# A change to a kernel

A Trainium2 kernel in raw Bass. Each change is traced through the code before it is run; then its result is given, and at the end why.

## The inputs

The reference program's inputs, by name, type and shape:

~~~text
x: float32 [2, 1024, 256]
ctx_1024: float32 [2, 77, 256]
mask_Bx1xS2_if1: int32 [2, 1, 77]
L0_attn_w_attn: float32 [256, 768]
L0_attn_b_attn: float32 [768]
L0_attn_w_proj: float32 [256, 256]
L0_attn_b_proj: float32 [256]
L0_xattn_Wq: float32 [256, 256]
L0_xattn_bq: float32 [256]
L0_xattn_Wk: float32 [256, 256]
L0_xattn_bk: float32 [256]
L0_xattn_Wv: float32 [256, 256]
L0_xattn_bv: float32 [256]
L0_xattn_Wo: float32 [256, 256]
L0_xattn_bo: float32 [256]
L0_ffn_centroids: float32 [8, 256]
L0_ffn_ln_g: float32 [8, 256]
L0_ffn_ln_b: float32 [8, 256]
L0_ffn_w1: float32 [8, 1024, 256]
L0_ffn_b1: float32 [8, 1024]
L0_ffn_w2: float32 [8, 256, 1024]
L0_ffn_b2: float32 [8, 256]
L1_attn_W_qkv: float32 [256, 3072]
L1_attn_b_qkv: float32 [3072]
L1_attn_W_out: float32 [1024, 256]
L1_attn_b_out: float32 [256]
L1_xattn_w_q: float32 [256, 256]
L1_xattn_b_q: float32 [256]
L1_xattn_w_k: float32 [256, 256]
L1_xattn_b_k: float32 [256]
L1_xattn_w_v: float32 [256, 256]
L1_xattn_b_v: float32 [256]
L1_xattn_w_o: float32 [256, 256]
L1_xattn_b_o: float32 [256]
L1_ffn_ln1_w: float32 [256]
L1_ffn_ln2_w: float32 [256]
L1_ffn_wq: float32 [256, 256]
L1_ffn_wk: float32 [256, 256]
L1_ffn_wv: float32 [256, 256]
L1_ffn_wo: float32 [256, 256]
L1_ffn_gate_w: float32 [8, 256]
L1_ffn_w1: float32 [8, 512, 256]
L1_ffn_w2: float32 [8, 256, 512]
L1_ffn_w3: float32 [8, 512, 256]
~~~

## The kernel

This version passes the check below. Parts that the changes do not touch are left out, as marked.

~~~python
import numpy as np
import concourse.bass as bass
from concourse import mybir
from contextlib import ExitStack
F32 = mybir.dt.float32
BF16 = mybir.dt.bfloat16
I32 = mybir.dt.int32
ALU = mybir.AluOpType
ACT = mybir.ActivationFunctionType
AX = mybir.AxisListType
B, S, D = 2, 1024, 256
T = B * S
P = 128
NT = T // P
KD = D // P
C = 256
NC = T // C
CT = C // P
SC = 77
HEADS = 16
E = 8
R = 256
# ... lines 23 to 52 left out
def wait(eng, sem, value):
    if not isinstance(value, int) or value > 0:
        eng.wait_ge(sem, value)
def zero_products(pe, G, bank, n):
    for _ in range(n):
        pe.matmul(bank, G["zerosb"][:, 0:P], G["zerosb"][:], start=True, stop=True)
class ResidualBias:
    def __init__(self, st, G, bias):
        self.X, self.bias = G["X"], bias
        self.rows, self.loaded = st.sb("bias", [P, 1, D]), st.sem("bias_loaded")
    def load(self, pool):
        pool.dma_start(self.rows[:, 0, :], self.bias.partition_broadcast(P)).then_inc(self.loaded, 16)
    def add(self, pool):
# ... lines 66 to 68 left out
class Stage:
# ... lines 70 to 78 left out
    def sb(self, name, shape, dt=F32):
        return self.ctx.enter_context(self.nc.sbuf_tensor(f"{self.name}_{name}", shape, dt))
    def ps(self, name, shape, dt=F32):
        return self.ctx.enter_context(self.nc.psum_tensor(f"{self.name}_{name}", shape, dt))
    def sem(self, name):
        self.sems.append(self.nc.alloc_semaphore(name=f"{self.name}_{name}"))
        return self.sems[-1]
    def block(self):
        return self.nc.Block()
class TokenWeights:
    def __init__(self, nc, G, tag, *, wo=None, wf=None, bf=None, fscale=None, wv=None, bv=None, gate=None, ln2=None,
                 rope=False):
        self.nc, self.G, self.tag, self.given = nc, G, tag, dict(wo=wo, wf=wf, bf=bf, fscale=fscale, wv=wv, bv=bv,
                                                                 gate=gate, ln2=ln2)
# ... lines 93 to 96 left out
    def __enter__(self):
        self.home = Stage(self.nc, self.tag + "w")
        sb, given = self.home.sb, self.given
# ... lines 100 to 104 left out
        def rows(name):
            w = given[name]
            return tile(name, [P, w.shape[0] // P, w.shape[1]], lambda t: t[:], w.rearrange("(k p) n -> p k n", p=P))
        def per_part(name):
# ... lines 109 to 125 left out
    def load(self, eng):
        for dst, src in self.loads:
            eng.dma_start(dst, src).then_inc(self.loaded, 16)
class ContextWeights:
# ... lines 130 to 133 left out
        sb, (ctxT, mask, layers) = self.home.sb, self.given
# ... lines 135 to 147 left out
    def load(self, eng):
        for dst, src in self.loads:
            eng.dma_start(dst, src).then_inc(self.loaded, 16)
def setup_stage(nc, G, x, context, weights):
    with Stage(nc, "init") as st:
        filled, shaped, done = st.sem("filled"), st.sem("shaped"), st.sem("done")
        mS = st.sb("maskS", [P, P])
        mT = st.sb("maskT", [P, P])
        counted = st.sem("counted")
# ... lines 157 to 163 stand in the diff
            def _(sp):
                context.load(sp)
                sp.dma_start(G["X"][:], x.rearrange("(t p) d -> p t d", p=P)).then_inc(G["x_loaded"], 16)
                weights.load(sp)
            @block.gpsimd
            def _(pool):
# ... lines 170 to 175 left out
                def select(t, view, pattern, base, mult, op, fill):
                    pool.affine_select(out=view, in_=view, compare_op=op, fill=fill, base=base,
                                       pattern=pattern, channel_multiplier=mult).then_inc(shaped, 1)
                select(None, G["ident"][:], [[-1, P]], 0, 1, ALU.not_equal, 1.0)
                select(None, mS[:], [[-1, P]], 0, 1, ALU.is_ge, NEG)
                select(None, mT[:], [[1, P]], 0, -1, ALU.is_ge, NEG)
                select(None, G["sel16"][:].rearrange("p (a r) -> p a r", r=32), [[-32, 4], [0, 32]], -16, 1,
# ... lines 183 to 189 stand in the diff
                dve.tensor_copy(G["identb"][:], G["ident"][:])
                dve.tensor_copy(G["maskS"][:], mS[:])
# ... lines 192 to 195 left out
                dve.memset(G["zerosb"][:], 0.0)
                for n, name in enumerate(whole_numbers):
# ... lines 198 to 204 stand in the diff
    v_parts = max(1, v_cols // 512)
    n_rows_units = CT * v_parts if v_cols else (CT if "gate" in has else 0)
# ... lines 207 to 214 left out
    with Stage(nc, tag) as st:
# ... lines 216 to 219 left out
        w_ld, n_loads = weights.loaded, weights.n
# ... lines 221 to 243 left out
        if HPG:
            vst = [st.sb(f"v{p}", [P, HPG // heads_group, CT, heads_group, hd + 1]) for p in range(2)]
        psY = [st.ps(f"psY{p}", [P, CT, D]) for p in range(2)]
        psX = [st.ps(f"psX{p}", [P, CT, KD, P]) for p in range(2)]
# ... lines 248 to 253 stand in the diff
        pu_ready, act_free, dve_free = st.sem("proj_ready"), st.sem("proj_free_act"), st.sem("proj_free_dve")
        keep_y = norm in ("ln_ln", "ln_rms")
# ... lines 256 to 261 left out
            z = xn if norm == "rms" else [st.sb(f"z{p}", [P, CT, D]) for p in range(2)]
# ... lines 263 to 301 left out
        def store_last(eng, which):
            if which == 0 and v_cols:
                eng.wait_ge(dve_free, NC * sum(dve_frees))
# ... lines 305 to 310 left out
        def all_stored(eng, last):
            for p in range(2):
                if NS:
                    eng.wait_ge(f_out[p], (NC // 2 - (last and p == LAST % 2)) * max(1, NS) * store_per_use)
                if v_cols:
                    eng.wait_ge(v_out[p], (NC // 2 - (last and p == LAST % 2)) * 16)
        with st.block() as block:
            @block.sync
            def _(sp):
                def step(front, back):
                    if front and attn is not None:
                        c, p, r = front
                        wait(sp, y_ready, c - 1)
                        sp.dma_start(ot[p][:], attn[:, c * C:(c + 1) * C].rearrange("(k p) t -> p k t", p=P)
                                     ).then_inc(o_ld[p], 16)
                    if not back:
                        for dst, src, sem in later_loads:
                            sp.dma_start(dst, src).then_inc(sem, 16)
# ... lines 329 to 335 stand in the diff
                    c, p, r = chunk(LAST)
                    sp.wait_ge(xn_ready if norm == "rms" else z_ready, NC)
                    sp.dma_start(rows_out[c * C:(c + 1) * C, :].rearrange("(t p) d -> p t d", p=P), z[p][:]
# ... lines 339 to 344 left out
            def _(pool):
                if rows_out is not None:
                    def step(front, back):
# ... lines 348 to 350 left out
                        pool.wait_ge(xn_ready if norm == "rms" else z_ready, c + 1)
# ... lines 352 to 354 left out
                    for p in range(2):
                        pool.wait_ge(z_out[p], (NC // 2 - p) * 16)
                    return
                if wide is not None:
# ... lines 359 to 368 left out
                    for b in range(2):
                        pool.wait_ge(fb_out[b], NC * NS // 2 * 16)
# ... lines 371 to 379 left out
            def _(pe):
# ... lines 381 to 387 left out
                def step(first, front, back):
                    if first and attn is not None:
                        c, p, r = first
                        if c == 0:
                            pe.wait_ge(w_ld, n_loads)
                        pe.wait_ge(o_ld[p], 16 * (r + 1))
                        wait(pe, y_free, c - 1)
                        for t in range(CT):
                            for k in range(kf):
                                mm = pe.matmul(psY[p][:, t, :], ot[p][:, k, t * P:(t + 1) * P], wo[:, k, :],
                                               start=(k == 0), stop=(k == kf - 1))
                        mm.then_inc(y_ready, 1)
                    if back:
                        c, p, r = back
                        if c == 0:
                            pe.wait_ge(w_ld, n_loads)
# ... lines 404 to 412 left out
                        for n, job in enumerate(jobs[:NU]):
# ... lines 414 to 416 left out
                            for k in range(KD):
                                if job[0] == "f":
                                    m = job[1]
                                    mm = pe.matmul(psP[slot][:, 0:C], wfs[:, k, m * P:(m + 1) * P], xT[p][:, k, :],
                                                   start=(k == 0), stop=(k == KD - 1))
                                elif v_cols:
                                    w = min(512, v_cols)
                                    _, t, v = job
                                    mm = pe.matmul(psP[slot][:, 0:w], xT[p][:, k, t * P:(t + 1) * P],
                                                   wvs[:, k, v * w:(v + 1) * w], start=(k == 0), stop=(k == KD - 1))
                                else:
                                    t = job[1]
                                    mm = pe.matmul(psP[slot][:, 0:E], xT[p][:, k, t * P:(t + 1) * P], wg[:, k, :],
# ... lines 430 to 441 left out
            def _(act):
# ... lines 443 to 451 left out
                def projections(middle):
# ... lines 453 to 455 left out
                    for s in range(NS):
# ... lines 457 to 473 left out
                        for i, u in enumerate(us):
# ... lines 475 to 478 left out
                            ins = act.activation(fo[b][:, i, :], psP[slot][:, 0:C], form, bias=bias)
                            if wide is None:
                                ins = act.activation(parts[b][:, i, 0, :], psP[slot][:, 0:C], form, bias=bias)
                            ins.then_inc(act_free, 1)
# ... lines 483 to 525 left out
            def _(dve):
# ... lines 527 to 529 left out
                if ln2s is not None:
                    dve.wait_ge(w_ld, n_loads)
                if x_loaded is not None:
                    dve.wait_ge(x_loaded, 16)
                dve.drain()
                def moments(src, rms):
                    for t in range(CT):
                        dve.bn_stats(stats[:, t, :], src(t))
                    dve.drain()
                    for t in range(CT):
                        ins = dve.bn_aggr(mv[:, t, :], stats[:, t, :])
                    if rms:
                        dve.drain()
                        dve.tensor_tensor(ms[:, :, 0:1], mv[:, :, 0:1], mv[:, :, 0:1], ALU.mult)
                        dve.drain()
                        ins = dve.tensor_tensor(ms[:, :, 1:2], ms[:, :, 0:1], mv[:, :, 1:2], ALU.add)
                    ins.then_inc(var_ready, 1)
                def inverse_root(c, q):
                    dve.wait_ge(sd_ready, c * passes + q + 1)
                    dve.reciprocal(rs[:], sd[:])
                    dve.drain()
                def row_of(c, t):
                    return resid[:, bass.ds(c * CT + t, 1), :].rearrange("p t d -> p (t d)")
                def first_moments(front):
                    c, p, r = front
                    if attn is not None:
                        rows = resid[:, bass.ds(c * CT, CT), :]
# ... lines 557 to 562 stand in the diff
                    inverse_root(c, 0)
                    wait(dve, turned, c - 1)
                    if norm == "rms":
# ... lines 566 to 568 left out
                    for t in range(CT):
                        if norm == "rms":
                            ins = dve.tensor_scalar(xn[p][:, t, :], row_of(c, t), rs[:, t, :], None, ALU.mult)
                        else:
                            ins = dve.tensor_scalar(xn[p][:, t, :], row_of(c, t), mv[:, t, 0:1], rs[:, t, :],
                                                    ALU.subtract, ALU.mult)
                    if norm == "ln":
                        ins.then_inc(xn_ready, 1)
                    elif norm == "rms":
                        dve.drain()
                        dve.tensor_tensor(xn[p][:], xn[p][:], ln2s[:].unsqueeze(1).broadcast_to([P, CT, D]), ALU.mult).then_inc(xn_ready, 1)
                    else:
                        ins.then_inc(kept_ready if norm == "ln_rms" else xn_ready, 1)
                        dve.drain()
                        moments(lambda t: xn[p][:, t, :], norm == "ln_rms")
                def normalise_again(front):
                    c, p, r = front
                    inverse_root(c, 1)
                    if norm == "ln_ln":
                        wait(dve, z_out[p], r * 16)
                        for t in range(CT):
                            ins = dve.tensor_scalar(z[p][:, t, :], xn[p][:, t, :],
                                                    mv[:, t, 0:1], rs[:, t, :], ALU.subtract, ALU.mult)
                        ins.then_inc(z_ready, 1)
                    else:
                        dve.wait_ge(y_kept, c + 1)
                        for t in range(CT):
                            ins = dve.tensor_scalar(xn[p][:, t, :], xn[p][:, t, :], rs[:, t, :], None, ALU.mult)
                        ins.then_inc(xn_ready, 1)
                def rotate(back):
                    c, p, r = back
                    if c == 0:
                        dve.wait_ge(w_ld, n_loads)
# ... lines 602 to 605 left out
                    dve.drain()
                    wait(dve, first_cast, c - 1)
                    dve.tensor_tensor(fo[p][:], straight[p][:], swapped[p][:], ALU.add).then_inc(rotated, 1)
                    dve.drain()
# ... lines 610 to 622 left out
                def values(middle):
                    c, p, r = middle
                    if c == 0:
                        dve.wait_ge(w_ld, n_loads)
# ... lines 627 to 633 left out
                    for t in range(CT):
                        for v in range(v_parts):
# ... lines 636 to 638 left out
                            if v_cols:
# ... lines 640 to 643 left out
                                if bvs is not None:
                                    dve.tensor_tensor(out, src, bvs[:, v * w:(v + 1) * w].rearrange(
                                        "p (g h r) -> p g h r", r=hd, h=heads_group), ALU.add).then_inc(dve_free, 1)
# ... lines 647 to 686 left out
        ready, stored, done = st.sem("ready"), st.sem("stored"), st.sem("done")
# ... lines 688 to 749 left out
    kt, sem = G["ctx_keys"][layer], G["ctx_loaded"][layer]
    loads = []
    for kind, parts in enumerate((CROSS_MAIN, CROSS_REST)):
# ... lines 753 to 762 left out
def cross_attention_stage(nc, G, tag, *, layer, q, o, masked, n_loads, bias, prefetch):
# ... lines 764 to 768 left out
    ROWS_K = [slice(64 * e, 64 * e + MAX_ROW) for e in range(2)]
    MAIN_K = [slice(64 * e, 64 * e + MAX_ROW + 2) for e in range(2)]
    REST_K = [slice(64 * e, 64 * e + CROSS_MAX) for e in range(2)]
    RING = 3
# ... lines 773 to 807 left out
        stored = [st.sem(f"stored{p}") for p in range(3)]
# ... lines 809 to 817 left out
        def load(eng, g, kind):
            for dst, src in loads_of(g, kind):
                eng.dma_start(dst, src).then_inc((main_ld, rest_ld)[kind][g % 4], 16)
# ... lines 821 to 1006 left out
def narrow_attention_stage(nc, G, tag, *, q, k, v, o, causal=False, bias=None, prefetch):
# ... lines 1008 to 1012 left out
    MAIN = [slice(64 * e, 64 * e + MAX_ROW) for e in range(2)]
    MAIN_MAX = [slice(64 * e, 64 * e + MAX_ROW + 2) for e in range(2)]
    RING = 4
    LAG = 3
    VC = hd + 1
# ... lines 1018 to 1022 left out
    NPER = len(periods)
# ... lines 1024 to 1042 left out
    whole = sum(cost(s) for s in stream(1))
# ... lines 1044 to 1047 left out
    CUT = NPOS
# ... lines 1049 to 1051 left out
        first = stream(g)[len(steps[0]) + 4:] if g == 0 else stream(g)[CUT:]
# ... lines 1053 to 1098 left out
        stored = [st.sem(f"stored{p}") for p in range(3)]
# ... lines 1100 to 1131 left out
                def load(g):
                    if g == 2:
                        sp.wait_ge(ones_set[1], 4)
                    wait(sp, pv_done, (g - 2) * NUG)
                    for which in range(2):
                        load_main(sp, g, which)
                    for which in range(2):
                        load_rest(sp, g, which)
# ... lines 1140 to 1391 left out
def wide_attention_stage(nc, G, tag, *, q, k, qb, kb, v, o, sums, bias, prefetch):
# ... lines 1393 to 1398 left out
    RING = QT
    NADD = 6
    added_at = (1, 1, 2, 3, 4, 4, 5, 6)
    with Stage(nc, tag) as st:
# ... lines 1403 to 1419 left out
        psR = st.ps("rows", [P, 2, 512])
# ... lines 1421 to 1434 left out
        stored = [st.sem(f"stored{w}") for w in range(2)]
        late_bias = ResidualBias(st, G, bias)
        with st.block() as block:
# ... lines 1438 to 1683 left out
            def _(dve):
# ... lines 1685 to 1687 left out
                dve.drain()
                dve.memset(G["tick"][:], 0.0).then_inc(set_up, 1)
                def maximum(piece, w, j):
                    g, p, r = piece
                    dve.wait_ge(s_ready, (2 * g + w) * ROWS + j + 1)
                    dve.tensor_reduce(mxw[:, j % 2, :, j // 2:j // 2 + 1], psR[:], AX.X, ALU.max).then_inc(s_free, 1)
                def join_maxima(piece, w):
                    dve.drain()
                    wait(dve, mt_ready, 2 * piece[0] + w)
                    dve.tensor_tensor(mx[:], mxw[:, 0], mxw[:, 1], ALU.max).then_inc(mx_ready, 1)
                def negate_max(piece, w):
# ... lines 1699 to 1704 left out
                    dve.drain()
                    dve.scalar_tensor_tensor(parts[:, 1, :], psR[0:ROWS, 0, 0:P], -1.0, parts[:, 0, :],
                                             ALU.mult, ALU.subtract).then_inc(mt_done, 1)
                def invert(u):
# ... lines 1709 to 1711 left out
                    dve.drain()
                    dve.reciprocal(inv[:], total[:]).then_inc(inv_done, 1)
                def normalize(u, w, r):
                    dve.wait_ge(rec_in, 16 * 2 * (u + 1))
                    wait(dve, stored[w], r * 16)
                    dve.wait_ge(o_copied, u + 1)
                    dve.tensor_tensor(on[w][:], osb[w][:], rec[:], ALU.mult).then_inc(o_done, 1)
# ... lines 1719 to 1749 left out
                two_halves_peeled(dve, n_groups, step)
def n_pieces(K):
# ... lines 1752 to 1758 stand in the diff
    NF = F // P
# ... lines 1760 to 1766 stand in the diff
        eq, cand, l2 = st.sb("eq", [P, NT, E]), st.sb("cand", [P, NT, E]), st.sb("l2", [P, NT, E])
        first = st.sb("first", [P, NT])
        oh = st.sb("onehot", [P, E, KN], BF16)
        before = st.sb("earlier", [P, 1 + E * KN])
        count_i, count = st.sb("count_i", [P, E], I32), st.sb("count", [P, E])
        base, delta = st.sb("base", [P, 1 + E]), st.sb("delta", [P, E])
        ge, owner, table = st.sb("ge", [P, NJ, E - 1]), st.sb("owner", [P, NJ]), st.sb("table", [1, NJ], I32)
        pos, posr = st.sb("pos", [P, E, KN]), st.sb("posr", [P, KN])
        pos_i, block_i, slot_i = (st.sb(n, [P, KN], I32) for n in ("pos_i", "block_i", "slot_i"))
        in_block = st.sb("in_block", [P, KN, NB], BF16)
        by_tile = st.sb("by_tile", [P, KN, 2, NB], BF16)
# ... lines 1778 to 1783 stand in the diff
        table_ready, blocks_ready = st.sem("table_ready"), st.sem("blocks_ready")
        tiles_ready, slots_ready = st.sem("tiles_ready"), st.sem("slots_ready")
        inverted, indices_ready = st.sem("inverted"), st.sem("indices_ready")
        xg = [st.sb(f"xg{p}", [P, RT, D]) for p in range(2)]
# ... lines 1788 to 1790 left out
        w2s = [st.sb(f"w2_{p}", [P, NF, D]) for p in range(2)]
        if affine:
            gb = [st.sb(f"gb{p}", [P, 2, KD]) for p in range(2)]
            b1s = [st.sb(f"b1_{p}", [P, NF]) for p in range(2)]
            b2s = [st.sb(f"b2_{p}", [P, RT, D]) for p in range(2)]
# ... lines 1796 to 1805 stand in the diff
        turned, xT_ready = st.sem("turned"), st.sem("xT_ready")
# ... lines 1807 to 1817 stand in the diff
                def step(front, back):
                    if not front:
# ... lines 1820 to 1826 stand in the diff
                                         ).then_inc(gb_ld[p], 16)
                    pairs = [(w1s[p], w1)] + ([(w3s[p], w3)] if w3 is not None else []) + [(w2s[p], w2)]
                    for dst, src in pairs:
                        sp.dma_start(dst[:], src[bass.ds(e, 1), :, :].rearrange("e (k p) n -> p (e k) n", p=P)
                                     ).then_inc(ld[p], 16)
# ... lines 1832 to 1859 stand in the diff
                    p = j % 2
                    wait(pool, turned, j - 1)
                    for t in range(RT):
                        n = j * RT + t
# ... lines 1864 to 1883 stand in the diff
                flat = oh[:].rearrange("p e s -> p (e s)")
                pe.matmul(psU[0][:, 0:E * KN], G["lowerb"][:], flat, start=True, stop=True)
                pe.matmul(psU[1][:, 0:E * KN], G["onesb"][:], flat, start=True, stop=True).then_inc(counted, 1)
                pe.wait_ge(tiles_ready, 2)
                for s in range(KN):
                    if s % (KN // 2) == 0:
                        pe.wait_ge(slots_ready, s // (KN // 2) + 1)
# ... lines 1891 to 1896 stand in the diff
                    wait(pe, xT_ready, j - 1)
                    for t in range(RT):
                        for k in range(KD):
                            mm = pe.transpose(psX[p][:, t, k, :], xg[p][:, t, k * P:(k + 1) * P], G["ident"][:])
                    mm.then_inc(turned, 1)
                def step(front, back):
                    if back:
# ... lines 1904 to 1906 left out
                        for n in range(UP):
                            if not (isinstance(j, int) and j == 0 and n < 4):
                                pe.wait_ge(u_free, j * UP + n - 3)
                            ws = w1s if w3 is None or n % 2 == 0 else w3s
                            m = n if w3 is None else n // 2
                            for k in range(KD):
# ... lines 1913 to 1928 stand in the diff
            @block.scalar
            def _(act):
                act.wait_ge(exp_in, 1)
# ... lines 1932 to 1937 stand in the diff
                        for m in range(NF if w3 is not None else 0):
                            act.wait_ge(u_ready, j * UP + 2 * m + 1)
                            if m >= 2:
                                act.wait_ge(u_free, j * UP + 2 * (m - 1))
                            act.activation(gate[:, m % 2, :], psU[2 * m % 4][:, 0:R], ACT.Silu).then_inc(gated, 1)
                    if front:
                        j, p, r = front
# ... lines 1945 to 1951 stand in the diff
                                ins = act.activation(dst, psX[p][:, :, k, :], ACT.Identity, scale=gb[p][:, 0, k:k + 1],
                                                     bias=gb[p][:, 1, k:k + 1])
                            else:
                                ins = act.activation(dst, psX[p][:, :, k, :], ACT.Copy)
                        ins.then_inc(xT_ready, 1)
                two_halves_odd(act, NJ, step)
            @block.vector
            def _(dve):
                def op(ins):
                    dve.drain()
                def signal(sem):
                    dve.memset(G["tick"][:], 0.0).then_inc(sem, 1)
# ... lines 1964 to 1979 left out
                dve.drain()
# ... lines 1981 to 1986 left out
                dve.wait_ge(counted, 1)
# ... lines 1988 to 2014 left out
                for half in range(2):
                    some = slice(half * KN // 2, (half + 1) * KN // 2)
                    dve.tensor_tensor(in_slot[:, some, :], G["count"][:].unsqueeze(1).broadcast_to([P, KN // 2, P]),
                                      slot_i[:, some].unsqueeze(2).broadcast_to([P, KN // 2, P]), ALU.is_equal
                                      ).then_inc(slots_ready, 1)
                dve.wait_ge(exp_out, 1)
                op(dve.tensor_scalar(first[:], ex[:], 1.0, None, ALU.add))
# ... lines 2022 to 2027 stand in the diff
                op(dve.scalar_tensor_tensor(spare[:], token[:], 0.0, G["spare"][:, K - 1, 0:NB], ALU.is_equal, ALU.mult))
# ... lines 2029 to 2035 stand in the diff
                    j, p, r = back
                    if w3 is None:
# ... lines 2038 to 2043 left out
                    else:
                        for m in range(NF):
                            dve.wait_ge(gated, j * NF + m + 1)
# ... lines 2047 to 2069 stand in the diff
    K16 = nc.dram_tensor("k16_scratch", (3, B, D, S), BF16, kind="Internal").ap()
    V16 = nc.dram_tensor("v16_scratch", (HEADS // 4, 2 * B, P, 4, 4 * 17), F32, kind="Internal").ap()
    QKW = nc.dram_tensor("qk_wide_scratch", (2048, T), F32, kind="Internal").ap()
    QKB = nc.dram_tensor("qk_wide_bf16_scratch", (2048, T), BF16, kind="Internal").ap()
    VW = nc.dram_tensor("vw_scratch", (HEADS // 2, P, NT, 2 * 65), F32, kind="Internal").ap()
    CK = [nc.dram_tensor(f"ctx_k_scratch{i}", (3, D, B * SC), BF16, kind="Internal").ap() for i in range(2)]
    CM = nc.dram_tensor("mask_scratch", (1, HEADS // 2 * B * SC), BF16, kind="Internal").ap()
    OA = nc.dram_tensor("attn_scratch", (D, T), F32, kind="Internal").ap()
# ... lines 2078 to 2084 stand in the diff
    with Stage(nc, "g") as g:
        for name in ("X", "Y"):
# ... lines 2087 to 2092 stand in the diff
        G["tiles"], G["starts"] = g.sb("tiles", [P, 2 * NT]), g.sb("starts", [P, n_pieces(2)])
        G["spare"], G["zeros"] = g.sb("spare", [P, 2, n_pieces(2) * R // P]), g.sb("zeros", [P, 2 * NT * E])
        G["zerosb"] = g.sb("zerosb", [P, 512], BF16)
# ... lines 2096 to 2100 left out
        G["weights_loaded"] = {tag: g.sem(f"weights_loaded_{tag}") for tag in ("c", "t0", "t1", "t2", "t3", "t4", "t5", "t6")}
# ... lines 2102 to 2104 left out
        with weights("t0", wf=A["wf0"], bf=A["bf0"], wv=A["wv0"], bv=A["bv0"], rope=True) as w:
# ... lines 2106 to 2109 left out
            token_stage(nc, G, "t0", w, x_loaded=G["x_loaded"], norm="ln", resid=G["X"], units=units(Q16, K16), outs=V16,
                        later_loads=ctx[0] + ctx[1])
        with weights("t1", wo=A["wo0"], wf=A["wq1"], bf=A["bq1"]) as w:
            narrow_attention_stage(nc, G, "a0", causal=True, bias=A["bo0"], prefetch=w, **a16)
            token_stage(nc, G, "t1", w, norm="ln", attn=OA, resid=G["X"], units=units(Q16))
# ... lines 2115 to 2125 stand in the diff
                                 sums=SW, bias=A["bo3"], prefetch=w)
            token_stage(nc, G, "t4", w, norm="ln", attn=OW, resid=G["X"], units=units(Q16))
        with weights("t5", wo=A["wo4"], wf=A["wf5"], fscale=A["ln1"], wv=A["wv5"]) as w:
            cross_attention_stage(nc, G, "a4", layer=1, q=Q16, o=OA, masked=False, n_loads=16 * len(ctx[1]), bias=A["bo4"],
                                  prefetch=w)
# ... lines 2131 to 2138 stand in the diff
    per_part = lambda v: c(v.reshape(-1, P).T)
    swap = np.arange(D) ^ 1
# ... lines 2141 to 2183 left out
def kernel(**inputs):
    import concourse.bacc as bacc
    from concourse.bass_utils import run_bass_kernel_spmd
    nc = bacc.Bacc("TRN2", target_bir_lowering=False, num_devices=1)
    arrays, args = {}, {}
# ... lines 2189 to 2195 stand in the diff
~~~

## The check

Each version is built for the chip and then run in the instruction-level simulator with its race detector on. The run must end, and the outputs must be finite and agree with the reference within bounds. A version can fail by a data race, a semaphore race, a deadlock, NaN or inf, wrong values, a read of memory that it has not written, or a refusal by the build. The simulator fills memory that was never written with NaN and refuses most reads of bytes that still belong to an earlier tile.

## Change 1, to the kernel above

~~~diff
--- before.py
+++ after.py
@@ -157,7 +157,7 @@
         NB = [n_pieces(k) * R // P for k in (1, 2)]
         whole_numbers = {"expert": ([[0, NT], [1, E]], -E, 0), "count": ([[1, P]], 0, 0), "part": ([[0, 1]], 0, 1),
                          "tiles": ([[P, 2 * NT]], P, 0), "starts": ([[R, n_pieces(2)]], 0, 0),
-                         "spare": ([[T, 2], [P, NB[1]]], T + P, 1)}
+                         "spare": ([[T, 2], [0, NB[1] // 2], [P, 2]], T + P, 1)}
         ints = {name: st.sb(f"{name}_i", list(G[name].shape), I32) for name in whole_numbers}
         with st.block() as block:
             @block.sync
@@ -183,7 +183,8 @@
                        ALU.not_equal, 1.0)
                 select(None, G["lower"][:], [[1, P]], 0, -1, ALU.is_gt, 0.0)
                 for name, (pattern, first, per_part) in whole_numbers.items():
-                    pool.iota(ints[name][:], pattern=pattern, base=first, channel_multiplier=per_part).then_inc(counted, 1)
+                    whole = ints[name][:].rearrange("p k (n t) -> p k n t", t=2) if name == "spare" else ints[name][:]
+                    pool.iota(whole, pattern=pattern, base=first, channel_multiplier=per_part).then_inc(counted, 1)
             @block.vector
             def _(dve):
                 dve.wait_ge(shaped, 5)
@@ -198,7 +199,8 @@
                     dve.wait_ge(counted, n + 1)
                     dve.tensor_copy(G[name][:], ints[name][:])
 def token_stage(nc, G, tag, weights, *, norm, attn=None, resid=None, units=(), wide=None, heads_group=4, hd=16, outs=None,
-                wide_b=None, x_loaded=None, rows_out=None, later_loads=()):
+                wide_b=None, x_loaded=None, rows_out=None, later_loads=(),
+                sums=None, rows_loaded=None):
     has, kf, v_cols, rope = weights.has, weights.kf, weights.v_cols, weights.rope
     n_units = len(units)
     n_rot = n_units if rope else 0
@@ -248,6 +250,7 @@
         psP = [st.ps(f"psP{p}", [P, 512]) for p in range(RP)]
         o_ld = [st.sem(f"attn_loaded{p}") for p in range(2)]
         last_out, last_parts = st.sem("last_stored"), st.sem("last_parts_ready")
+        x_stored = st.sem("x_stored")
         y_ready, y_free = st.sem("y_ready"), st.sem("y_free")
         var_ready, sd_ready = st.sem("var_ready"), st.sem("sd_ready")
         xn_ready, turned, xT_ready = st.sem("xn_ready"), st.sem("turned"), st.sem("xT_ready")
@@ -329,7 +332,15 @@
                     elif wide is not None:
                         store_sets(sp, back)
                         store_values(sp, back)
+                    elif sums is not None:
+                        c, p, r = back
+                        sp.wait_ge(y_free, c + 1)
+                        for first in (c * C, T)[:1 + (c == 0)]:
+                            sp.dma_start(sums[first:first + C, :].rearrange("(t p) d -> p t d", p=P),
+                                         G["X"][:, c * CT:(c + 1) * CT, :]).then_inc(x_stored, 16)
                 in_halves(step)
+                if sums is not None:
+                    sp.wait_ge(x_stored, 16 * (NC + 1))
                 if wide is not None:
                     all_stored(sp, False)
                 elif rows_out is not None:
@@ -557,6 +568,8 @@
                         dve.wait_ge(y_ready, c + 1)
                         dve.tensor_tensor(rows, psY[p][:], rows, ALU.add).then_inc(y_free, 1)
                         dve.drain()
+                    if rows_loaded is not None:
+                        dve.wait_ge(rows_loaded[c], 16)
                     moments(lambda t: row_of(c, t), norm == "rms")
                 def normalise(front):
                     c, p, r = front
@@ -1752,7 +1765,8 @@
     n = K * T // R + E - 1
     assert n % 2
     return n
-def moe_stage(nc, G, tag, K, rows, results, *, F, w1, w2, w3=None, b1=None, b2=None, g=None, b=None, out=None, prefetch=None):
+def moe_stage(nc, G, tag, K, rows, sums, table_of_weights, *, F, w1, w2, w3=None, b1=None, b2=None, g=None, b=None, reload=None,
+              prefetch=None):
     NJ = n_pieces(K)
     NB = NJ * R // P
     KN = K * NT
@@ -1760,7 +1774,6 @@
     RT = R // P
     UP = NF * (2 if w3 is not None else 1)
     affine = g is not None
-    QUARTER = NT // 4
     with Stage(nc, tag) as st:
         lg = G["logits"]
         top = st.sb("top", [P, K, NT])
@@ -1778,6 +1791,13 @@
         in_slot = st.sb("in_slot", [P, KN, P], BF16)
         token, spare = st.sb("token", [P, NB]), st.sb("spare", [P, NB])
         to, fro = st.sb("to", [P, NB], I32), st.sb("fro", [P, NB], I32)
+        onto, beyond = st.sb("onto", [P, NB], I32), st.sb("beyond", [P, NB], I32)
+        row_of, column_of, weight_at = (st.sb(n, [P, NB], I32) for n in ("row_of", "column_of", "weight_at"))
+        of_slot = [st.sb(f"of_slot{p}", [P, RT]) for p in range(2)]
+        weight_ready, table_stored = st.sem("weight_ready"), st.sem("table_stored")
+        slot_weights_ready = st.sem("slot_weights_ready")
+        w_ld = [st.sem(f"slot_weights_loaded{p}") for p in range(2)]
+        y_added = st.sem("y_added")
         ex, weight = st.sb("ex", [P, NT]), st.sb("weight", [P, K, NT])
         oh_ready, counted = st.sem("oh_ready"), st.sem("counted")
         exp_in, exp_out = st.sem("exp_in"), st.sem("exp_out")
@@ -1796,10 +1816,10 @@
         gate = st.sb("gated", [P, 2, R])
         h = [st.sb(f"h{p}", [P, NF, R]) for p in range(2)]
         yo = [st.sb(f"y{p}", [P, RT, D]) for p in range(2)]
-        got = st.sb("got", [P, K, NT, D])
+        biased = st.sb("biased", [P, RT, D]) if affine else None
         psX = [st.ps(f"psX{p}", [P, RT, KD, P]) for p in range(2)]
         psU = [st.ps(f"psU{i}", [P, 512]) for i in range(4)]
-        psD = [st.ps(f"psD{p}", [P, RT, D]) for p in range(2)]
+        psD = [st.ps(f"psD{t}", [P, D]) for t in range(RT)]
         ld = [st.sem(f"loaded{p}") for p in range(2)]
         gb_ld = [st.sem(f"scales_loaded{p}") for p in range(2)]
         x_ld = [st.sem(f"rows_loaded{p}") for p in range(2)]
@@ -1807,11 +1827,8 @@
         u_ready, u_free, gated = st.sem("up_ready"), st.sem("up_free"), st.sem("gate_ready")
         d_ready, y_ready = st.sem("down_ready"), st.sem("y_ready")
         stored = [st.sem(f"stored{p}") for p in range(2)]
-        fetched = [st.sem(f"fetched{q}") for q in range(4)]
-        ready, sent = st.sem("ready"), st.sem("sent")
         n_ld = 16 * (3 + RT if affine else 3)
         uses = [(NJ + 1) // 2, NJ // 2]
-        X = G["X"]
         with st.block() as block:
             @block.sync
             def _(sp):
@@ -1820,7 +1837,7 @@
                         return
                     j, p, r = front
                     e = sp.value_load(table[0:1, bass.ds(j, 1)], min_val=0, max_val=E - 1)
-                    wait(sp, d_ready, j - 1)
+                    wait(sp, d_ready, RT * (j - 1))
                     if affine:
                         for i, src in enumerate((g, b)):
                             sp.dma_start(gb[p][:, i, :], src[bass.ds(e, 1), :, :].rearrange("e p k -> p (e k)")
@@ -1832,28 +1849,20 @@
                     if affine:
                         sp.dma_start(b1s[p][:], b1[bass.ds(e, 1), :, :].rearrange("e p k -> p (e k)")
                                      ).then_inc(ld[p], 16)
-                        wait(sp, y_ready, j - 1)
+                        wait(sp, y_ready, RT * (j - 1))
                         for t in range(RT):
                             sp.dma_start(b2s[p][:, t, :], b2[bass.ds(e, 1), :].broadcast_to([P, D])
                                          ).then_inc(ld[p], 16)
-                if prefetch:
-                    prefetch.load(sp)
+                    if prefetch and isinstance(j, int) and j == 2:
+                        prefetch.load(sp)
                 sp.wait_ge(table_ready, 1)
                 two_halves_odd(sp, NJ, step)
                 for p in range(2):
                     sp.wait_ge(stored[p], 16 * RT * uses[p])
-                for q in range(4):
-                    for k in range(K):
-                        at = (k * NT + q * QUARTER) * P
-                        sp.dma_start(got[:, k, q * QUARTER:(q + 1) * QUARTER, :],
-                                     results[at:at + QUARTER * P, :].rearrange("(t p) d -> p t d", p=P)
-                                     ).then_inc(fetched[q], 16)
-                if out is not None:
-                    for t in range(0, NT, 2):
-                        sp.wait_ge(ready, t + 2)
-                        sp.dma_start(out[t * P:(t + 2) * P, :].rearrange("(t p) d -> p t d", p=P), X[:, t:t + 2, :]
-                                     ).then_inc(sent, 16)
-                    sp.wait_ge(sent, 16 * NT // 2)
+                if reload is not None:
+                    for c in range(NC):
+                        sp.dma_start(G["X"][:, c * CT:(c + 1) * CT, :],
+                                     sums[c * C:(c + 1) * C, :].rearrange("(t p) d -> p t d", p=P)).then_inc(reload[c], 16)
             @block.gpsimd
             def _(pool):
                 def gather(j):
@@ -1864,20 +1873,38 @@
                         pool.indirect_dma_start(xg[p][:, t, :], None, rows,
                                                 bass.IndirectOffsetOnAxis(ap=fro[:, n:n + 1], axis=0)
                                                 ).then_inc(x_ld[p], 16)
+                def gather_weights(j):
+                    p = j % 2
+                    for t in range(RT):
+                        n = j * RT + t
+                        pool.indirect_dma_start(of_slot[p][:, t:t + 1], None, table_of_weights[0:P * KN, :],
+                                                bass.IndirectOffsetOnAxis(ap=weight_at[:, n:n + 1], axis=0)
+                                                ).then_inc(w_ld[p], 16)
                 def scatter(j):
                     p = j % 2
-                    pool.wait_ge(y_ready, j + 1)
+                    if j:
+                        pool.wait_ge(stored[1 - p], 16 * RT * ((j - 1) // 2 + 1))
+                    else:
+                        pool.wait_ge(y_added, 16)
                     for t in range(RT):
+                        pool.wait_ge(y_ready, RT * j + t + 1)
                         n = j * RT + t
-                        pool.indirect_dma_start(results, bass.IndirectOffsetOnAxis(ap=to[:, n:n + 1], axis=0),
-                                                yo[p][:, t, :], None).then_inc(stored[p], 16)
+                        pool.indirect_dma_start(sums, bass.IndirectOffsetOnAxis(ap=onto[:, n:n + 1], axis=0),
+                                                yo[p][:, t, :], None, compute_op=ALU.add).then_inc(stored[p], 16)
+                pool.dma_start(sums[0:T, :].rearrange("(t p) d -> p t d", p=P), G["Y"][:], accum_op=ALU.add).then_inc(y_added, 16)
                 pool.wait_ge(indices_ready, 1)
                 gather(0)
                 gather(1)
+                pool.wait_ge(slot_weights_ready, 1)
+                pool.wait_ge(table_stored, 16)
+                gather_weights(0)
+                gather_weights(1)
                 for j in range(NJ):
                     if j + 2 < NJ:
                         gather(j + 2)
                     scatter(j)
+                    if j + 2 < NJ:
+                        gather_weights(j + 2)
             @block.tensor
             def _(pe):
                 pe.wait_ge(oh_ready, 1)
@@ -1891,6 +1918,7 @@
                     mm = pe.matmul(psU[2][:, 0:2 * NB], in_slot[:, s, :], by_tile[:, s].rearrange("p a n -> p (a n)"),
                                    start=s == 0, stop=s == KN - 1)
                 mm.then_inc(inverted, 1)
+                zero_products(pe, G, psU[3][:], 20)
                 def turn(front):
                     j, p, r = front
                     pe.wait_ge(x_ld[p], 16 * RT * (r + 1))
@@ -1913,16 +1941,16 @@
                                 mm = pe.matmul(psU[n % 4][:, 0:R], ws[p][:, k, m * P:(m + 1) * P], xT[p][:, k, :],
                                                start=(k == 0), stop=(k == KD - 1))
                             mm.then_inc(u_ready, 1)
-                        wait(pe, y_ready, j - 1)
                         for t in range(RT):
+                            wait(pe, y_ready, RT * (j - 1) + t + 1)
                             if t == 1 and front:
                                 turn(front)
                             for m in range(NF):
                                 if t == 0 and (m == 0 or m > NF - 4):
                                     pe.wait_ge(u_free, j * UP + max(m + 1, NF - 3) * (UP // NF))
-                                mm = pe.matmul(psD[p][:, t, :], h[p][:, m, t * P:(t + 1) * P], w2s[p][:, m, :],
+                                mm = pe.matmul(psD[t][:], h[p][:, m, t * P:(t + 1) * P], w2s[p][:, m, :],
                                                start=(m == 0), stop=(m == NF - 1))
-                        mm.then_inc(d_ready, 1)
+                            mm.then_inc(d_ready, 1)
                     else:
                         turn(front)
                 two_halves_odd(pe, NJ, step)
@@ -1932,6 +1960,9 @@
                 act.activation(ex[:], first[:], ACT.Exp).then_inc(exp_out, 1)
                 act.wait_ge(blocks_ready, 1)
                 act.activation(by_tile[:, :, 1, :], in_block[:], ACT.Copy, scale=G["part"][:, 0:1]).then_inc(tiles_ready, 1)
+                act.wait_ge(weight_ready, 1)
+                act.dma_start(table_of_weights[0:P * KN, :].rearrange("(p s) a -> p (s a)", p=P),
+                              weight[:].rearrange("p k t -> p (k t)")).then_inc(table_stored, 16)
                 def step(front, back):
                     if back:
                         j, p, r = back
@@ -1945,7 +1976,7 @@
                         if affine:
                             act.wait_ge(gb_ld[p], 32 * (r + 1))
                         act.wait_ge(turned, j + 1)
-                        wait(act, d_ready, j - 1)
+                        wait(act, d_ready, RT * (j - 1))
                         for k in range(KD):
                             dst = xT[p][:, k, :].rearrange("p (t q) -> p t q", q=P)
                             if affine:
@@ -2022,6 +2053,7 @@
                 op(dve.reciprocal(weight[:, 0, :], first[:]))
                 if K == 2:
                     op(dve.tensor_tensor(weight[:, 1, :], ex[:], weight[:, 0, :], ALU.mult))
+                signal(weight_ready)
                 dve.wait_ge(inverted, 1)
                 op(dve.tensor_copy(spare[:], psU[2][:, NB:2 * NB]))
                 op(dve.tensor_tensor(token[:], psU[2][:, 0:NB], spare[:], ALU.add))
@@ -2029,7 +2061,13 @@
                 op(dve.scalar_tensor_tensor(to[:], token[:], -float(P), spare[:], ALU.add, ALU.add))
                 op(dve.tensor_scalar(fro[:], to[:], T - 1, None, ALU.bitwise_and))
                 signal(indices_ready)
-                op(dve.tensor_tensor(X[:], X[:], G["Y"][:], ALU.add))
+                dve.tensor_scalar(row_of[:], to[:], P - 1, KN.bit_length() - 1, ALU.bitwise_and, ALU.logical_shift_left)
+                dve.tensor_scalar(column_of[:], to[:], P.bit_length() - 1, KN - 1, ALU.logical_shift_right, ALU.bitwise_and)
+                dve.tensor_scalar(beyond[:], to[:], K * T, K - 1, ALU.bitwise_and, ALU.logical_shift_right)
+                dve.drain()
+                dve.tensor_tensor(weight_at[:], row_of[:], column_of[:], ALU.add)
+                op(dve.tensor_tensor(onto[:], fro[:], beyond[:], ALU.add))
+                signal(slot_weights_ready)
                 def step(front, back):
                     if not back:
                         return
@@ -2047,23 +2085,17 @@
                             dve.wait_ge(u_ready, j * UP + 2 * m + 2)
                             dve.tensor_tensor(h[p][:, m, :], psU[(2 * m + 1) % 4][:, 0:R], gate[:, m % 2, :],
                                               ALU.mult).then_inc(u_free, 2)
-                    dve.wait_ge(d_ready, j + 1)
                     wait(dve, stored[p], 16 * RT * r)
-                    if affine:
-                        dve.tensor_tensor(yo[p][:], psD[p][:], b2s[p][:], ALU.add).then_inc(y_ready, 1)
-                    else:
-                        dve.tensor_copy(yo[p][:], psD[p][:]).then_inc(y_ready, 1)
+                    dve.wait_ge(w_ld[p], 16 * RT * (r + 1))
+                    for t in range(RT):
+                        dve.wait_ge(d_ready, RT * j + t + 1)
+                        rows_of_t = psD[t][:]
+                        if affine:
+                            dve.tensor_tensor(biased[:, t, :], psD[t][:], b2s[p][:, t, :], ALU.add)
+                            dve.drain()
+                            rows_of_t = biased[:, t, :]
+                        dve.tensor_scalar(yo[p][:, t, :], rows_of_t, of_slot[p][:, t:t + 1], None, ALU.mult).then_inc(y_ready, 1)
                 two_halves_odd(dve, NJ, step)
-                dve.drain()
-                for q in range(4):
-                    dve.wait_ge(fetched[q], 16 * K)
-                    for k in range(K):
-                        for t in range(q * QUARTER, (q + 1) * QUARTER):
-                            ins = dve.scalar_tensor_tensor(X[:, t, :], got[:, k, t, :], weight[:, k, t:t + 1],
-                                                           X[:, t, :], ALU.mult, ALU.add)
-                            if k == K - 1:
-                                ins.then_inc(ready, 1)
-                        dve.drain()
 def decoder(nc, A, out):
     G = {"cos": A["cos"], "sin": A["sin"]}
     Q16 = nc.dram_tensor("q16_scratch", (3, B, D, S), BF16, kind="Internal").ap()
@@ -2078,7 +2110,8 @@
     SW = nc.dram_tensor("sums_wide_scratch", (2, 2, 4, 512), F32, kind="Internal").ap()
     OW = nc.dram_tensor("attn_wide_scratch", (1024, T), F32, kind="Internal").ap()
     ZD = nc.dram_tensor("rows_scratch", (T, D), F32, kind="Internal").ap()
-    RE = nc.dram_tensor("results_scratch", (2 * T + n_pieces(2) * R, D), F32, kind="Internal").ap()
+    SE = nc.dram_tensor("sums_scratch", (T + R, D), F32, kind="Internal").ap()
+    WT = nc.dram_tensor("slot_weights_scratch", (2 * T, 1), F32, kind="Internal").ap()
     def units(*scratches):
         return [scr[:, :, m * P:(m + 1) * P, :] for scr in scratches for m in range(KD)]
     a16 = dict(q=Q16, k=K16, v=V16, o=OA)
@@ -2087,6 +2120,7 @@
             G[name] = g.sb(name, [P, NT, D])
         G["ident"], G["lower"], G["ones"], G["sel16"] = (g.sb(n, [P, P]) for n in ("ident", "lower", "ones", "sel16"))
         G["x_loaded"] = g.sem("x_loaded")
+        rows_loaded = [g.sem(f"rows_loaded{c}") for c in range(NC)]
         G["identb"], G["maskS"], G["maskT"] = (g.sb(n, [P, P], BF16) for n in ("identb", "maskSb", "maskTb"))
         G["lowerb"], G["onesb"] = g.sb("lowerb", [P, P], BF16), g.sb("onesb", [P, P], BF16)
         G["expert"], G["count"], G["part"] = g.sb("expert", [P, NT, E]), g.sb("count", [P, P]), g.sb("part", [P, 1])
@@ -2115,11 +2149,11 @@
         with weights("t2", wo=A["wo1"], gate=A["cent"]) as w:
             cross_attention_stage(nc, G, "a1", layer=0, q=Q16, o=OA, masked=True, n_loads=16 * len(ctx[0]), bias=A["bo1"],
                                   prefetch=w)
-            token_stage(nc, G, "t2", w, norm="ln_ln", attn=OA, resid=G["X"], rows_out=ZD)
+            token_stage(nc, G, "t2", w, norm="ln_ln", attn=OA, resid=G["X"], rows_out=ZD, sums=SE)
         with weights("t3", wf=A["wf3"], bf=A["bf3"], wv=A["wv3"], bv=A["bv3"]) as w:
-            moe_stage(nc, G, "e2", 1, ZD, RE, F=1024, w1=A["w1_2"], w2=A["w2_2"], b1=A["b1_2"], b2=A["b2_2"],
-                      g=A["g_2"], b=A["b_2"], prefetch=w)
-            token_stage(nc, G, "t3", w, norm="ln", resid=G["X"], units=[None] * 16, wide=QKW, wide_b=QKB, outs=VW,
+            moe_stage(nc, G, "e2", 1, ZD, SE, WT, F=1024, w1=A["w1_2"], w2=A["w2_2"], b1=A["b1_2"], b2=A["b2_2"],
+                      g=A["g_2"], b=A["b_2"], reload=rows_loaded, prefetch=w)
+            token_stage(nc, G, "t3", w, rows_loaded=rows_loaded, norm="ln", resid=G["X"], units=[None] * 16, wide=QKW, wide_b=QKB, outs=VW,
                         heads_group=2, hd=64)
         with weights("t4", wo=A["wo3"], wf=A["wq4"], bf=A["bq4"]) as w:
             wide_attention_stage(nc, G, "a3", q=QKW[0:1024], k=QKW[1024:2048], qb=QKB[0:1024], kb=QKB[1024:2048], v=VW, o=OW,
@@ -2131,8 +2165,8 @@
             token_stage(nc, G, "t5", w, norm="ln_rms", attn=OA, resid=G["X"], units=units(Q16, K16), outs=V16)
         with weights("t6", wo=A["wo5"], ln2=A["ln2"], gate=A["gate"]) as w:
             narrow_attention_stage(nc, G, "a5", prefetch=w, **a16)
-            token_stage(nc, G, "t6", w, norm="rms", attn=OA, resid=G["Y"], rows_out=ZD)
-        moe_stage(nc, G, "e6", 2, ZD, RE, F=512, w1=A["w1_6"], w3=A["w3_6"], w2=A["w2_6"], out=out)
+            token_stage(nc, G, "t6", w, norm="rms", attn=OA, resid=G["Y"], rows_out=ZD, sums=out)
+        moe_stage(nc, G, "e6", 2, ZD, out, WT, F=512, w1=A["w1_6"], w3=A["w3_6"], w2=A["w2_6"])
 def layout(inputs):
     a = {k: np.asarray(v) for k, v in inputs.items()}
     c = np.ascontiguousarray
@@ -2189,7 +2223,7 @@
     for name, a in layout(inputs).items():
         arrays[f"in_{name}"] = a
         args[name] = nc.dram_tensor(f"in_{name}", a.shape, mybir.dt.from_np(a.dtype), kind="ExternalInput").ap()
-    out = nc.dram_tensor("out", (T, D), F32, kind="ExternalOutput").ap()
+    out = nc.dram_tensor("out", (T + R, D), F32, kind="ExternalOutput").ap()
     decoder(nc, args, out)
     r = run_bass_kernel_spmd(nc, [arrays], core_ids=[0])
-    return r.results[0]["out"].reshape(B, S, D)
+    return r.results[0]["out"][0:T].reshape(B, S, D)
~~~

### Trace

1. Hunks in order.
- setup: the iota for `spare` becomes [[T,2],[0,NB[1]//2],[P,2]] over a 4-D view.
- token_stage: new `sums`, `rows_loaded`, `x_stored`. SP stores G["X"] to `sums`; DVE waits on `rows_loaded[c]`.
- moe_stage signature: `sums`, `table_of_weights` and `reload` replace `results` and `out`.
- moe buffers: `onto`, `beyond`, `row_of`, `column_of`, `weight_at`, `of_slot`, `biased`; `got` goes. psD becomes RT tensors [P, D]. Semaphores `weight_ready`, `table_stored`, `slot_weights_ready`, `w_ld`, `y_added` come; `fetched`, `ready`, `sent` go.
- SP: d_ready and y_ready counts times RT, prefetch at j == 2, `reload` instead of fetch and output.
- Pool: accumulate of Y, weight gathers, ordered accumulating scatters.
- PE: 20 zero products in psU[3], psD per t. ACT: weight-table store. DVE: index arithmetic and scaled rows.
- decoder: SE of T + R rows, WT of 2T rows; `out` is T + R rows, sliced at the end.

2. Spare indices. n_pieces(2) = 4096/256 + 7 = 23, so NB[1] = 46 and the view is [P, 2, 23, 2], matching the pattern. The value is T·k + P·(n%2) + T + P + p. With token 0, `to` = T(k+1) + 128(n%2) + p. For K = 1, `to & 2048` gives 2048, and `fro` is 128(n%2) + p, so `onto` lies in 2048..2303. For K = 2, `(to & 4096) >> 1` gives 2048 again. Both fit T + R = 2304. Real rows have `beyond` = 0, so `onto` is the token row.

3. Are indices repeated in one accumulating scatter? The DMA page of the Trainium skill says a repeated index in one DMA keeps only one addend. One column n has 128 partitions; its spares differ by p. A piece belongs to one expert, which takes a token once, so real rows differ too. The two DMAs of one j carry n%2 = 0 and 1, so their spares are apart as well, and their real rows are different tokens.

4. Order between pieces. The same page requires an accumulate to wait for earlier ones on the same bytes. scatter(0) waits `y_added` 16. scatter(1) waits stored[0] >= 32; scatter(2) waits stored[1] >= 32; scatter(3) waits stored[0] >= 64. For the last of 15, j = 14 waits stored[1] >= 32·7 = 224, all of its seven uses. Each threshold is the full count of everything issued on that semaphore so far, so no early engine increments of a later DMA can fill it. This closes.

5. Who writes `sums` first? SP writes 256 rows per chunk, plus rows T..T+255 at c == 0 (C = 256 = R), after `sp.wait_ge(y_free, c + 1)`, which follows the X update in t2. In t6 resid is Y, and X is only read. There are nine stores; `sp.wait_ge(x_stored, 16 * (NC + 1))` = 144 waits for all. Adding Y afterwards reproduces the removed X + Y. The branch heading the `elif` chain is `if not back:`.

6. Weight table. Row `p*KN + s` holds weight[p, s], s = k·NT + t. `row_of` = (to & 127) << 4 or 5; `column_of` = (to >> 7) & (KN−1). For to = (k·NT + t)·128 + p this is the right entry, and spares land at columns 0 or 1, in bounds. Both scalar ops of each instruction are bitwise on int32. The sums stay under 4096, exact in fp32. `dve.drain()` stands before the adds, and `op` drains before `signal`. ACT stores the table after `weight_ready`; Pool waits `table_stored` 16 before gathering. ACT's new wait needs DVE's exp result only, which ACT produced earlier, so no cycle.

7. `of_slot` reuse. gather_weights(j+2) follows scatter(j), which waited y_ready RT·j + 2, so DVE has read both columns. DVE waits w_ld[p] >= 32(r+1). Closed.

8. Counts. PE at j = 0 waits −1 and 0, skipped. At j = 1, t = 0 it waits y_ready 1; t = 1 waits 2. At j = 14 it waits 27 and 28. DVE waits d_ready 2j + 1 and 2j + 2; PE increments once per t. SP and ACT wait d_ready 2(j−1), which ends piece j−2 and frees w1s, w2s and xT of that parity. b2s waits y_ready 2(j−1), likewise. No engine waits on its own future work. `yo[p]` is rewritten after stored[p] >= 32r.

9. PSUM. psX take two banks of 2 KiB, psU four, psD two tensors of 1 KiB. Does psD[1] share psD[0]'s bank? DVE reads psD[0] after d_ready 2j + 1 while PE writes psD[1]. The PSUM page of the Trainium skill makes any such pair in one bank and quadrant a collision. psU is declared 512 wide though 256 columns are used, which hints at sizing banks by hand. If psum_tensor gives each tensor its own bank, the total is eight and they are apart. No printed line fixes the placement, so this stays a real risk. Accumulation itself would survive sharing, since each group ends before the next group's start.

10. zero_products writes psU[3] 20 times with zerosb. The next writer of psU[3] is PE with start at k = 0, in program order, and nobody reads the bank in between.

11. DVE affine path: `biased` is written, drained, then read by tensor_scalar, and y_ready comes after both. The scalar is [P, 1] fp32 in SBUF; psD is the one PSUM input. Legal.

12. Reload. SP waits for all of stored[0] and stored[1], 256 and 224 at NJ = 15, then loads X, one semaphore per chunk. DVE in t3 waits rows_loaded[c] before `moments`, its first read of X. moe no longer touches X.

13. Is `rows_loaded[c]` a legal index, and does j == 2 arrive as an integer? Both hang on `in_stages` and `two_halves_odd`, which are left out. The token code tests `c == 0` without guarding the type. The moe code guards with isinstance, so a peeled j = 2 is intended. A register-valued c would fail in building; a j never equal to integer 2 would leave t3 waiting for weights.

14. Removed waits: `fetched`, `ready` and `sent` go with all their users. SBUF shrinks by `got`. Final output: SP waits for every scatter before the block ends, and the slice [0:T] drops the spare rows.

15. Weighing: no certain fault in the printed lines. The riskiest new access is the accumulating scatter into `sums`, closed by `pool.wait_ge(stored[1 - p], 16 * RT * ((j - 1) // 2 + 1))`. The half-bank psD pair is the strongest remaining danger, which would be a bank conflict; the unseen loop helpers come next. The forecast is a pass with limited confidence.

Verdict before the run: it passes the check (chance of passing: 57 in 100).

### Result

The version passed the check. It also gave the right result on a Trainium2 chip.

## Why change 1 passed

A near version failed with a data race:

~~~text
PsumBankConflict: PSUM bank conflict (core 0): DVE READ(e2_psD0) and the earlier PE WRITE(e2_psD0) both use PSUM bank 6, partitions 0-31, and nothing orders them: the earlier instruction is PE instruction #3857 and engine DVE is only synchronized with PE instructions through #3845.
Prior Instruction I-9635 :  PE Matmult out=[dt.float32@e2_psD0_set+256:[[512, 128], [1, 256]]] in=[dt.float32@e2_w2_0_set+1792:[[2048, 128], [1, 256]], dt.float32@e2_h0_set+1920:[[2048, 128], [1, 128]]] start_tensor_calc=False stop_tensor_calc=True tile_size=(128, 128) tile_position=(0, 0)  update:S[e2_down_ready]++1
[cut]
~~~

From that version to this one (the hunks that bear on the fault; one other is left out):

~~~diff
--- before.py
+++ after.py
@@ -1820,5 +1820,5 @@
         psX = [st.ps(f"psX{p}", [P, RT, KD, P]) for p in range(2)]
         psU = [st.ps(f"psU{i}", [P, 512]) for i in range(4)]
-        psD = [st.ps(f"psD{p}", [P, RT, D]) for p in range(2)]
+        psD = [st.ps(f"psD{t}", [P, D]) for t in range(RT)]
         ld = [st.sem(f"loaded{p}") for p in range(2)]
         gb_ld = [st.sem(f"scales_loaded{p}") for p in range(2)]
@@ -1942,6 +1942,6 @@
                                                start=(k == 0), stop=(k == KD - 1))
                             mm.then_inc(u_ready, 1)
-                        wait(pe, y_ready, RT * (j - 1))
                         for t in range(RT):
+                            wait(pe, y_ready, RT * (j - 1) + t + 1)
                             if t == 1 and front:
                                 turn(front)
@@ -1949,5 +1949,5 @@
                                 if t == 0 and (m == 0 or m > NF - 4):
                                     pe.wait_ge(u_free, j * UP + max(m + 1, NF - 3) * (UP // NF))
-                                mm = pe.matmul(psD[p][:, t, :], h[p][:, m, t * P:(t + 1) * P], w2s[p][:, m, :],
+                                mm = pe.matmul(psD[t][:], h[p][:, m, t * P:(t + 1) * P], w2s[p][:, m, :],
                                                start=(m == 0), stop=(m == NF - 1))
                             mm.then_inc(d_ready, 1)
@@ -2090,7 +2090,7 @@
                     for t in range(RT):
                         dve.wait_ge(d_ready, RT * j + t + 1)
-                        rows_of_t = psD[p][:, t, :]
+                        rows_of_t = psD[t][:]
                         if affine:
-                            dve.tensor_tensor(biased[:, t, :], psD[p][:, t, :], b2s[p][:, t, :], ALU.add)
+                            dve.tensor_tensor(biased[:, t, :], psD[t][:], b2s[p][:, t, :], ALU.add)
                             dve.drain()
                             rows_of_t = biased[:, t, :]
~~~

The place that could break is the hand-over of the down projection. `mm.then_inc(d_ready, 1)` now fires once per `t`, so DVE may read t = 0 while PE still writes t = 1. What keeps this apart is `psD = [st.ps(f"psD{t}", [P, D]) for t in range(RT)]`, with `wait(pe, y_ready, RT * (j - 1) + t + 1)` before each tensor is overwritten.

The near version kept `psD[p]` as [P, RT, D]: 2 · 256 · 4 = 2048 bytes, one bank for both halves. The message's write is `e2_psD0_set+256`, the t = 1 half, with m = 7 (1792 = 7 · 256, 1920 = 7 · 256 + 128). DVE was synchronized only through #3845, likely the last t = 0 matmul: four transposes and eight matmuls reach #3857. The read is likely of t = 0.

The deciding rule is the Trainium skill's PSUM page: two engines in one bank and quadrant collide, disjoint columns included. The message enforces the same. In the kernel before the change, one `d_ready` per piece came after both halves, and PE alternated between two banks. That the two smaller tensors sit in different banks is shown by the pass, not by a printed line.

The trace in hindsight. The forecast was right. Step 9 found the deciding place but left it open, resting on unprinted placement; step 8 closed the per-`t` waits. The result settles that doubt, and the one on left-out lines in step 13 (the loop helpers).

Step 12, "moe no longer touches X", is false: under `reload`, moe_stage's SP writes `G["X"][:, c * CT:(c + 1) * CT, :]`; what is gone is the DVE work on X and SP's store of X to `out`.

Step 9, "256 columns are used", is false for `psU[3]`: `zero_products(pe, G, psU[3][:], 20)` writes all 512 of its columns. The bank count is not affected.

Step 6, "needs DVE's exp result only", is false: `signal(weight_ready)` also follows `dve.wait_ge(counted, 1)`, met by PE. There is still no cycle.

Step 15 ranked the scatter first; the near run shows the `psD` hand-over failing. Counts 27, 28, 144, 224 and 256 hold on recounting.

To carry over. When a completion signal is split from once per piece to once per part, check that the parts lie in different PSUM banks, since disjoint columns of one bank and quadrant still collide between two engines. Check also that the writer's wait covers the reads of each part before that part is overwritten.
